# A change to a kernel

A Trainium2 kernel in Tile. Each change is traced through the code before it is run; then its result is given, and at the end why.

## The inputs

From the reference program:

~~~python
kernel_name = 'mk_sandwich_d1_jaxref_r4_d6f964'
~~~

The reference program's inputs, by name, type and shape:

~~~text
L0_attn_x: float32 [4, 1024, 256]
L0_attn_ln1_g: float32 [256]
L0_attn_ln1_b: float32 [256]
L0_attn_wq: float32 [256, 256]
L0_attn_wk: float32 [256, 256]
L0_attn_wv: float32 [256, 256]
L0_attn_wo: float32 [256, 256]
L0_attn_bo: float32 [256]
L0_attn_ln2_g: float32 [256]
L0_attn_ln2_b: float32 [256]
L0_attn_w_ff1: float32 [256, 1024]
L0_attn_b_ff1: float32 [1024]
L0_attn_w_ff2: float32 [1024, 256]
L0_attn_b_ff2: float32 [256]
L0_attn_w_d: float32 [256, 256]
L0_attn_b_d: float32 [256]
L0_ffn_norm_w: float32 [256]
L0_ffn_w1: float32 [1024, 256]
L0_ffn_w3: float32 [1024, 256]
L0_ffn_w2: float32 [256, 1024]
L0_ffn_gate_w: float32 [8, 256]
L0_ffn_a1: float32 [8, 16, 256]
L0_ffn_b1: float32 [8, 1024, 16]
L0_ffn_a3: float32 [8, 16, 256]
L0_ffn_b3: float32 [8, 1024, 16]
L0_ffn_a2: float32 [8, 16, 1024]
L0_ffn_b2: float32 [8, 256, 16]
~~~

## The kernel

This version passes the check below. Lines that stand in the diff are not repeated here, as marked.

~~~python
from contextlib import ExitStack
import concourse.bass as bass
import concourse.tile as tile
from concourse import mybir
from concourse.masks import make_identity
from concourse._compat import with_exitstack
F32 = mybir.dt.float32
U32 = mybir.dt.uint32
AF = mybir.ActivationFunctionType
ALU = mybir.AluOpType
AX = mybir.AxisListType
P = 128
D = 256
DC = D // P
HEADS, DH = 4, 64
FF = 1024
FC = FF // P
E, R = 8, 16
SCALING = 2.0
QK_SCALE = DH ** -0.25
NB, NTOK = 4, 1024
TB = 4
BLK = TB * P
BPB = NTOK // BLK
NBLK = NB * BPB
V_LN1G, V_LN1B, V_LN2G, V_LN2B, V_BFF2, V_NORM, V_BFF1 = 0, 2, 4, 6, 8, 10, 12
@with_exitstack
def sandwich_kernel(
    ctx: ExitStack,
    tc: tile.TileContext,
    x: bass.AP,
    vecs: bass.AP,
    wqv: bass.AP,
    wk: bass.AP,
    wo: bass.AP,
    bo: bass.AP,
    wff1: bass.AP,
    wff2: bass.AP,
    wd: bass.AP,
    bd: bass.AP,
    a13: bass.AP,
    gate: bass.AP,
    w1: bass.AP,
    w3: bass.AP,
    b1: bass.AP,
    b3: bass.AP,
    a2: bass.AP,
    w2: bass.AP,
    b2: bass.AP,
    out: bass.AP,
):
    nc = tc.nc
    PSUM = bass.MemoryType.PSUM
    wp = ctx.enter_context(tc.tile_pool(name="wp", bufs=1))
    sm = ctx.enter_context(tc.tile_pool(name="sm", bufs=2))
    xp = ctx.enter_context(tc.tile_pool(name="xp", bufs=4))
    bp = ctx.enter_context(tc.tile_pool(name="bp", bufs=1))
    big = ctx.enter_context(tc.tile_pool(name="big", bufs=2))
    qp = ctx.enter_context(tc.tile_pool(name="qp", bufs=2))
    mp1 = ctx.enter_context(tc.tile_pool(name="mp1", bufs=1))
    mp2 = ctx.enter_context(tc.tile_pool(name="mp2", bufs=2))
    ps = ctx.enter_context(tc.tile_pool(name="ps", bufs=2, space=PSUM))
    phh = ctx.enter_context(tc.tile_pool(name="phh", bufs=2, space=PSUM))
    pyy = ctx.enter_context(tc.tile_pool(name="pyy", bufs=1, space=PSUM))
    ident = wp.tile([P, P], F32, tag="ident", name="ident")
    make_identity(nc, ident)
    ones = wp.tile([P, P], F32, tag="ones", name="ones")
    nc.gpsimd.memset(ones, 1.0)
    neghalf = wp.tile([P, 2 * TB], F32, tag="neghalf", name="neghalf")
    nc.gpsimd.memset(neghalf, -0.5)
# ... lines 71 to 77 stand in the diff
        nc.gpsimd.memset(t, 0.0)
        cbds.append(t)
    xts = {}
    def tokens(ap, i):
        return ap[i * BLK : (i + 1) * BLK, :].rearrange("(p t) d -> p t d", t=TB)
    def load_x(i):
        xt = xp.tile([P, TB, D], F32, tag="x", name=f"x_{i}")
        nc.sync.dma_start(out=xt, in_=tokens(x, i))
        xts[i] = xt
    def load_w(eng, src, shape, name, pattern=None, **kw):
        t = wp.tile(shape, F32, tag=name, name=name)
        eng.dma_start(out=t, in_=src.rearrange(pattern, **kw) if pattern else src)
        return t
    load_x(0)
    vec = load_w(nc.scalar, vecs, [P, 20], "vec")
    wqv_s = load_w(nc.scalar, wqv, [P, DC, 2 * D], "wqv_s", "(c p) f -> p c f", p=P)
    load_x(1)
    wk_s = load_w(nc.scalar, wk, [P, DC, D], "wk_s", "(c p) f -> p c f", p=P)
    wo_s = load_w(nc.scalar, wo, [P, DC, D], "wo_s", "(c p) f -> p c f", p=P)
    bo_s = load_w(nc.scalar, bo.partition_broadcast(P), [P, D], "bo_s")
    wff2_s = mp1.tile([P, FC, D], F32, tag="actA", name="wff2_s")
    nc.sync.dma_start(out=wff2_s, in_=wff2.rearrange("(c p) f -> p c f", p=P))
    wd_s = load_w(nc.sync, wd, [P, DC, D], "wd_s", "(c p) f -> p c f", p=P)
    bd_s = load_w(nc.sync, bd.partition_broadcast(P), [P, D], "bd_s")
    wff1_s = load_w(nc.sync, wff1, [P, DC, FF], "wff1_s", "(c p) f -> p c f", p=P)
    a13_s = load_w(nc.sync, a13, [P, DC, D], "a13_s", "(c p) f -> p c f", p=P)
    gate_s = load_w(nc.sync, gate, [P, DC, E], "gate_s", "(c p) f -> p c f", p=P)
    w1_s = load_w(nc.sync, w1, [P, DC, FF], "w1_s", "(c p) f -> p c f", p=P)
    b1_s = load_w(nc.sync, b1, [P, FF], "b1_s")
    w3_s = load_w(nc.sync, w3, [P, DC, FF], "w3_s", "(c p) f -> p c f", p=P)
    b3_s = load_w(nc.sync, b3, [P, FF], "b3_s")
# ... lines 109 to 121 stand in the diff
    def flip(out_, in_):
        pe[0] += 2 * P
# ... lines 124 to 143 stand in the diff
        nc.vector.tensor_scalar(a[:, 0, :], mv[:, :, 1], eps, None, ALU.add)
        nc.vector.reciprocal(q, a[:, 0, :])
        nc.vector.tensor_tensor(q, q, mv[:, :, 1], ALU.mult)
        nc.vector.tensor_scalar(a[:, 1, :], q, eps2, None, ALU.add)
# ... lines 148 to 168 stand in the diff
    def prepare_attn():
        bv = small([P, DC], "bv", "bv", 1)
        pv = psum("pv")
        for v in range(DC):
            for c in range(DC):
# ... lines 174 to 187 stand in the diff
        for c in range(DC):
            for h in range(2):
                pt = psum(f"pwt_{c}_{h}")
# ... lines 191 to 197 stand in the diff
                for c in range(DC):
                    mm(pw[:, k * D : (k + 1) * D], wff2T[:, c, (f + k) * P : (f + k + 1) * P],
                       wd_s[:, c, :], c == 0, c == DC - 1)
# ... lines 201 to 215 stand in the diff
            for c in range(DC):
# ... lines 217 to 241 stand in the diff
            hT = blk([P, DC, BLK], "hT", f"hT_{i}")
            def to_h(c, pt):
                nc.scalar.activation(
                    hT[:, c, :], pt, AF.Identity, bias=vcol(V_LN1B, c), scale=vcol(V_LN1G, c)
                )
            yield from transposed(z_t[:, h * TB : (h + 1) * TB, :], f"h{i}", to_h)
            q_t = blk([P, TB, D], f"q{h}", f"q_{i}")
            q_ts.append(q_t)
            for jj in range(0, TB, 2):
                pq = psum(f"pq_{i}_{jj}")
                for j in (jj, jj + 1):
                    for c in range(DC):
                        mm(pq[:, (j - jj) * D : (j - jj + 1) * D], hT[:, c, j * P : (j + 1) * P],
                           wqv_s[:, c, 0:D], c == 0, c == DC - 1)
                q4 = pq.rearrange("p (h d) -> p h d", d=DH)
                qmax = small([P, 2 * HEADS], "qmax", f"qmax_{i}_{jj}")
                nc.vector.tensor_reduce(qmax, q4, AX.X, ALU.max)
                nc.vector.tensor_tensor(
# ... lines 260 to 265 stand in the diff
                for cc in range(DC):
# ... lines 267 to 302 stand in the diff
            for jj in range(0, TB, 2):
                pt = psum(f"pkt_{b}_{h}_{jj}")
                for j in (jj, jj + 1):
                    for c in range(DC):
# ... lines 307 to 324 stand in the diff
                mm(pctx[:, c * P : (c + 1) * P], wqv_s[:, cc, D + c * P : D + (c + 1) * P],
                   zk[:, cc, c * P : (c + 1) * P], cc == 0, cc == DC - 1)
        for c in range(DC):
            for o in (0, DH):
# ... lines 329 to 354 stand in the diff
                for c in range(DC):
                    mm(pa[:, (j - jj) * D : (j - jj + 1) * D], qT[:, c, j * P : (j + 1) * P],
                       mix[:, c, :], c == 0, c == DC - 1)
            nc.vector.tensor_tensor(
# ... lines 359 to 373 stand in the diff
        yield lambda: i - 1 in fed if i else once.done
        gs = [big.tile([P, FC // 2, BLK], F32, tag="big", name=f"g_{i}_{h}") for h in range(2)]
        for f in range(FC):
            pf = psum(f"pf_{i}_{f}")
            for c in range(DC):
                mm(pf, wff1_s[:, c, f * P : (f + 1) * P], h2T[:, c, :], c == 0, c == DC - 1)
# ... lines 380 to 394 stand in the diff
            for c in range(DC):
                mm(py[:, D : 2 * D], h2T[:, c, js], wd_s[:, c, :], c == 0, c == DC - 1)
            for f in range(FC):
                mm(py[:, 0:D], gs[f // 4][:, f % 4, js], wff2d_s[:, f, :], f == 0, f == FC - 1)
            nc.vector.scalar_tensor_tensor(
# ... lines 400 to 422 stand in the diff
            nc.scalar.activation(tT[:, c, :], pt, AF.Copy, scale=vcol(V_NORM, c))
        yield from transposed(t, f"t{i}", to_t)
        turned.add(i)
        pl = psum(f"pl_{i}")
        for j in range(TB):
            for c in range(DC):
                mm(pl[:, j * E : (j + 1) * E], tT[:, c, j * P : (j + 1) * P], gate_s[:, c, :],
# ... lines 430 to 458 stand in the diff
            for j in range(TB):
# ... lines 460 to 475 stand in the diff
            for c in range(DC):
                mm(pu, a13_s[:, c, a * P : (a + 1) * P], tT[:, c, :], c == 0, c == DC - 1)
# ... lines 478 to 490 stand in the diff
        def banks(n):
            return [phh.tile([P, BLK], F32, tag=f"ph{a}", name=f"ph{a}_{i}_{n}") for a in range(2)]
        def base(f):
            ph = banks(f)
            for a, (w, bw) in enumerate(wbs):
                for c in range(DC):
                    mm(ph[a], w[:, c, f * P : (f + 1) * P], tT[:, c, :], c == 0, False)
            return ph
        def inner(f, k, ph):
            for a, (w, bw) in enumerate(wbs):
                mm(ph[a], bw[:, f * P : (f + 1) * P], us[a][:, k, :], False, True,
# ... lines 502 to 526 stand in the diff
        po = banks("o")
        def share(j):
            return po[j // 2][:, j % 2 * D : (j % 2 + 1) * D]
        def up(j, f):
            mm(share(j), halves[f // 4][:, f % 4, j * P : (j + 1) * P], w2_s[:, f, :],
               j % 2 == 0 and f == 0, False, skip_group_check=True)
        def finish(jj):
            for j in (jj, jj + 1):
                mm(share(j), ym[0][:, j * P : (j + 1) * P], b2_s, False, j % 2 == 1, skip_group_check=True)
# ... lines 536 to 599 stand in the diff
            h = next(self.steps, None)
            took = now() - began
            self.left -= took
            if h is None:
                self.done, self.left = True, 0.0
# ... lines 605 to 615 stand in the diff
            for b in range(NB)
        ]
# ... lines 618 to 659 stand in the diff
    import concourse.bacc as _bacc
    import concourse.tile as _tile
    from concourse import mybir as _mybir
    from concourse.bass_utils import run_bass_kernel_spmd as _run
    g = {n[3:]: _np.asarray(v) for n, v in inputs.items()}
    shape = g["attn_x"].shape
    laid = {
        "x": g["attn_x"].reshape(NB * NTOK, D),
        "vecs": _np.concatenate([g[n].reshape(-1, P).T for n in _VECS], axis=1),
        "wqv": _np.concatenate([g["attn_wq"], g["attn_wv"]], axis=1),
        "wk": g["attn_wk"],
        "wo": g["attn_wo"],
        "bo": g["attn_bo"],
        "wff1": g["attn_w_ff1"],
        "wff2": g["attn_w_ff2"],
        "wd": g["attn_w_d"],
        "bd": g["attn_b_d"],
        "a13": _np.concatenate([g["ffn_a1"].reshape(E * R, D), g["ffn_a3"].reshape(E * R, D)], axis=0).T,
        "gate": g["ffn_gate_w"].T,
        "w1": g["ffn_w1"].T,
        "w3": g["ffn_w3"].T,
        "b1": g["ffn_b1"].transpose(0, 2, 1).reshape(E * R, FF),
        "b3": g["ffn_b3"].transpose(0, 2, 1).reshape(E * R, FF),
        "a2": g["ffn_a2"].reshape(E * R, FF).T,
        "w2": g["ffn_w2"].T,
        "b2": g["ffn_b2"].transpose(0, 2, 1).reshape(E * R, D),
    }
    nc = _bacc.Bacc("TRN2", target_bir_lowering=False, num_devices=1)
    arrays, args = {}, []
    for name, a in laid.items():
        a = _np.ascontiguousarray(a)
        arrays[f"in_{name}_dram"] = a
        args.append(nc.dram_tensor(f"in_{name}_dram", a.shape, _mybir.dt.from_np(a.dtype), kind="ExternalInput").ap())
    args.append(nc.dram_tensor("out_0_dram", (NB * NTOK, D), F32, kind="ExternalOutput").ap())
    with _tile.TileContext(nc) as tc:
        sandwich_kernel(tc, *args)
    r = _run(nc, [arrays], core_ids=[0])
    return r.results[0]["out_0_dram"].reshape(shape)
~~~

## The check

Each version is built for the chip and then run in the instruction-level simulator with its race detector on. The run must end, and the outputs must be finite and agree with the reference within bounds. A version can fail by a data race, a semaphore race, a deadlock, NaN or inf, wrong values, a read of memory that it has not written, or a refusal by the build. The simulator fills memory that was never written with NaN and refuses most reads of bytes that still belong to an earlier tile. Tile gives a tile its slot at its first write; tiles of one tag take their slots in the order in which the code first writes them, while other ready work may be reordered; a deadlock over slots is found when the kernel is built.

## Change 1, to the kernel above

~~~diff
--- before.py
+++ after.py
@@ -71,7 +71,7 @@
     eidx = wp.tile([P, E, R], F32, tag="eidx", name="eidx")
     for e in range(E):
         nc.gpsimd.memset(eidx[:, e, :], float(e))
-    eidx_f = eidx.rearrange("p e r -> p (e r)")
+    eidx_b = eidx.rearrange("p e r -> p (e r)").unsqueeze(1).to_broadcast([P, TB, P])
     cbds = []
     for c in range(DC):
         t = wp.tile([P, P], F32, tag=f"cbd{c}", name=f"cbd{c}")
@@ -109,13 +109,33 @@
     a2_s = load_w(nc.sync, a2, [P, FC, P], "a2_s", "(c p) f -> p c f", p=P)
     w2_s = load_w(nc.sync, w2, [P, FC, D], "w2_s", "(c p) f -> p c f", p=P)
     b2_s = load_w(nc.sync, b2, [P, D], "b2_s")
+    free = {"V": 0.0, "A": 0.0, "G": 0.0}
+    pe, idle = [0.0], [0.0]
+    slots, last = [0.0, 0.0], [0]
+    def now():
+        return pe[0] / 2400.0 + idle[0]
+    def plan(engine, cost, after):
+        free[engine] = max(free[engine], now(), after) + cost
+        return free[engine] + 0.1
+    def V(cost, after=0.0):
+        return plan("V", cost, after)
+    def A(cost, after=0.0):
+        return plan("A", cost, after)
+    def G(cost, after=0.0):
+        return plan("G", cost, after)
+    def calm():
+        return free["V"] - 0.5
     def psum(name):
+        last[0] = slots.index(min(slots))
+        slots[last[0]] = 1e9
         return ps.tile([P, BLK], F32, tag="ps", name=name)
+    def read_out(end, slot=None):
+        slots[last[0] if slot is None else slot] = end
+        return end
     def blk(shape, tag, name):
         return bp.tile(shape, F32, tag=tag, name=name)
     def small(shape, tag, name, bufs=None):
         return sm.tile(shape, F32, tag=tag, name=name, **({"bufs": bufs} if bufs else {}))
-    pe = [0.0]
     def mm(out_, lhsT, rhs, start, stop, **kw):
         pe[0] += 4 * max(rhs.shape[-1], 64)
         nc.tensor.matmul(out_, lhsT=lhsT, rhs=rhs, start=start, stop=stop, **kw)
@@ -124,20 +144,22 @@
         nc.tensor.transpose(out_, in_, ident)
     def vcol(v, c):
         return vec[:, v + c : v + c + 1]
-    def stats(t, name, bufs=2):
-        st = small([P, TB, 6], "st", f"st_{name}")
-        mv = small([P, TB, 2], "mv" if bufs == 2 else "mvl", f"mv_{name}", bufs)
-        for j in range(TB):
+    def tiles(name):
+        return (small([P, TB, 6], "st", f"st_{name}", 6),
+                small([P, TB, 2], f"mv{name[:2]}", f"mv_{name}", 5))
+    def stats(t, st, mv, js, after=0.0):
+        for j in js:
             nc.vector.bn_stats(out=st[:, j, :], in_=t[:, j, :])
             nc.vector.bn_aggr(out=mv[:, j, :], in_=st[:, j, :])
-        return mv
-    def rsqrt(mv, eps, name):
-        a = small([P, TB], "rsa", f"rsa_{name}", 4)
-        r = small([P, TB], "rs", f"rs_{name}", 4)
+            end = V(0.57, after)
+        return end
+    def rsqrt(mv, eps, name, after=0.0):
+        a = small([P, TB], "rsa", f"rsa_{name}", 6)
+        r = small([P, TB], "rs", f"rs_{name}", 6)
         nc.vector.tensor_scalar(a, mv[:, :, 1], eps, None, ALU.add)
         nc.gpsimd.tensor_tensor(r, a, neghalf[:, 0:TB], ALU.pow)
-        return a, r
-    def rsqrt2(mv, eps, eps2, name, tag):
+        return a, r, G(1.0, V(0.15, after))
+    def rsqrt2(mv, eps, eps2, name, tag, after=0.0):
         a = small([P, 2, TB], "r2a", f"r2a_{name}", 4)
         q = small([P, TB], "r2q", f"r2q_{name}", 4)
         r = small([P, 2, TB], tag, f"r2_{name}", 6)
@@ -148,21 +170,35 @@
         nc.gpsimd.tensor_tensor(
             r.rearrange("p a t -> p (a t)"), a.rearrange("p a t -> p (a t)"), neghalf, ALU.pow
         )
-        nc.vector.tensor_tensor(r[:, 1, :], r[:, 1, :], r[:, 0, :], ALU.mult)
-        return r
-    def normalize(dst, src, mv, r):
-        for j in range(TB):
-            nc.vector.tensor_scalar(
-                dst[:, j, :], src[:, j, :], mv[:, j, 0:1], r[:, j : j + 1],
-                ALU.subtract, ALU.mult,
-            )
+        return r, G(1.0, V(0.6, after))
+    def less_mean(mv, r, name):
+        m = small([P, TB], "lm", f"lm_{name}", 6)
+        nc.vector.scalar_tensor_tensor(m, mv[:, :, 0], -1.0, r, ALU.mult, ALU.mult)
+        return m, V(0.15)
+    def normalize(dst, src, mv, r, lm, lm_end, who):
+        ends = []
+        for j, w in enumerate(who):
+            if w == "V":
+                nc.vector.tensor_scalar(
+                    dst[:, j, :], src[:, j, :], mv[:, j, 0:1], r[:, j : j + 1],
+                    ALU.subtract, ALU.mult,
+                )
+                ends.append(V(0.41))
+            else:
+                nc.scalar.activation(
+                    dst[:, j, :], src[:, j, :], AF.Identity, bias=lm[:, j : j + 1],
+                    scale=r[:, j : j + 1],
+                )
+                ends.append(A(0.4, lm_end))
+        return max(ends)
     def transposed(src, name, evacuate):
         for c in range(DC):
             pt = psum(f"pt_{name}_{c}")
             for j in range(TB):
                 flip(pt[:, j * P : (j + 1) * P], src[:, j, c * P : (c + 1) * P])
             evacuate(c, pt)
-            yield 1.2 * c
+            end = read_out(A(0.6, now() + 0.2))
+            yield end if c == DC - 1 else 0.0
     wff2d_s = wp.tile([P, FC, D], F32, tag="wff2d", name="wff2d")
     bff1_s = wp.tile([P, FC], F32, tag="bff1", name="bff1")
     cs_s = wp.tile([P, D], F32, tag="cs", name="cs")
@@ -174,14 +210,18 @@
                 mm(pv[:, v : v + 1], wqv_s[:, c, D + v * P : D + (v + 1) * P], vcol(V_LN1B, c),
                    c == 0, c == DC - 1)
         nc.vector.tensor_copy(bv, pv[:, 0:DC])
+        yield read_out(V(0.15, now() + 0.2))
         pw = psum("pw")
         for v in range(DC):
             mm(pw[:, 0:D], bv[:, v : v + 1].to_broadcast([P, P]), wo_s[:, v, :], v == 0, v == DC - 1)
         nc.vector.tensor_tensor(bo_s, bo_s, pw[:, 0:D], ALU.add)
+        nc.vector.tensor_scalar(bo_s, bo_s, 1.0 / HEADS, None, ALU.mult)
+        read_out(V(0.8, now() + 0.2))
         for c in range(DC):
             nc.vector.tensor_scalar(
                 wqv_s[:, c, D : 2 * D], wqv_s[:, c, D : 2 * D], vcol(V_LN1G, c), None, ALU.mult
             )
+            V(0.41)
         yield 0.0
     def prepare_ff():
         wff2T = mp1.tile([P, DC, FF], F32, tag="actB", name="wff2T")
@@ -191,7 +231,8 @@
                 for j in range(4):
                     flip(pt[:, j * P : (j + 1) * P], wff2_s[:, h * 4 + j, c * P : (c + 1) * P])
                 nc.scalar.copy(wff2T[:, c, h * BLK : (h + 1) * BLK], pt)
-                yield 0.5
+                e = read_out(A(0.6, now() + 0.2))
+                yield e if c + h == 2 else 0.0
         for f in range(0, FC, 2):
             pw = psum(f"pwd_{f}")
             for k in range(2):
@@ -201,15 +242,18 @@
             nc.vector.tensor_copy(
                 wff2d_s[:, f : f + 2, :].rearrange("p f d -> p (f d)"), pw
             )
+            read_out(V(0.6, now() + 0.2))
             yield (lambda: 0 in asked) if f == 2 else 0.0
         pw = psum("pbd")
         for c in range(DC):
             mm(pw[:, 0:D], vcol(V_BFF2, c).to_broadcast([P, P]), wd_s[:, c, :], c == 0, c == DC - 1)
         nc.vector.tensor_tensor(bd_s, bd_s, pw[:, 0:D], ALU.add)
+        read_out(V(0.4, now() + 0.2))
         pw = psum("pcs")
         for c in range(DC):
             mm(pw[:, 0:D], ones, wd_s[:, c, :], c == 0, c == DC - 1)
         nc.vector.tensor_copy(cs_s, pw[:, 0:D])
+        read_out(V(0.4, now() + 0.2))
         yield 0.0
         pw = psum("pbf")
         for f in range(FC):
@@ -217,25 +261,38 @@
                 mm(pw[:, f : f + 1], wff1_s[:, c, f * P : (f + 1) * P], vcol(V_LN2B, c),
                    c == 0, c == DC - 1)
         nc.vector.tensor_tensor(bff1_s, vec[:, V_BFF1 : V_BFF1 + FC], pw[:, 0:FC], ALU.add)
+        read_out(V(0.15, now() + 0.2))
         for c in range(DC):
             nc.vector.tensor_scalar(
                 wff1_s[:, c, :], wff1_s[:, c, :], vcol(V_LN2G, c), None, ALU.mult
             )
+            V(1.2)
         yield 0.0
     qTs, norms, mixes, asked = {}, {}, {}, set()
     def front(b):
         z_t = big.tile([P, BPB * TB, D], F32, tag="big", name=f"z_{b}")
         k_t = big.tile([P, DC, NTOK], F32, tag="big", name=f"k_{b}")
         kmax = small([P, DC, BPB], "kmax", f"kmax_{b}")
+        rs = []
         for h in range(BPB):
             i = b * BPB + h
             if i not in xts:
                 load_x(i)
-            mv = stats(xts[i], f"x{i}", 5)
-            r = rsqrt2(mv, 1e-5, 1e-5, f"x{i}", "r2x")
+            st, mv = tiles(f"in{i}")
+            for js in ((0, 1), (2, 3)):
+                stats(xts[i], st, mv, js)
+                yield calm()
+            rs.append((mv, *rsqrt2(mv, 1e-5, 1e-5, f"x{i}", "r2x")))
+        for h in range(BPB):
+            i = b * BPB + h
+            mv, r, end = rs[h]
+            yield end
+            rr = small([P, TB], "rr", f"rr_x{i}")
+            nc.vector.tensor_tensor(rr, r[:, 0, :], r[:, 1, :], ALU.mult)
+            lm, e = less_mean(mv, rr, f"z{i}")
             norms[i] = (mv, r)
-            normalize(z_t[:, h * TB : (h + 1) * TB, :], xts[i], mv, r[:, 1, :])
-        yield 9.0
+            zs = normalize(z_t[:, h * TB : (h + 1) * TB, :], xts[i], mv, rr, lm, e, "VVAA")
+        yield zs
         q_ts = []
         for h in range(BPB):
             i = b * BPB + h
@@ -260,6 +317,7 @@
                     q_t[:, jj : jj + 2, :].rearrange("p t (h d) -> p (t h) d", h=HEADS), q4,
                     qmax.unsqueeze(2).to_broadcast([P, 2 * HEADS, DH]), ALU.subtract,
                 )
+                qs = read_out(V(1.37, now() + 0.2))
                 yield 0.0
             for c in range(DC):
                 pk = psum(f"pk_{i}_{c}")
@@ -267,36 +325,45 @@
                     mm(pk, wk_s[:, cc, c * P : (c + 1) * P], hT[:, cc, :], cc == 0, cc == DC - 1)
                 nc.vector.tensor_reduce(kmax[:, c, h : h + 1], pk, AX.X, ALU.max)
                 nc.scalar.copy(k_t[:, c, h * BLK : (h + 1) * BLK], pk)
+                read_out(max(V(0.7, now() + 0.2), A(0.6, now() + 0.2)))
                 yield 0.0
             qf = q_t.rearrange("p t d -> p (t d)")
             nc.scalar.activation(qf, qf, AF.Exp, scale=QK_SCALE)
-            q16 = q_t.rearrange("p t (h d) -> p (t h) d", h=HEADS)
+            qe = A(1.2, qs)
+            if h == 0:
+                later = qe
+        asked.add(b)
+        kbias = small([P, DC], "kbias", f"kbias_{b}")
+        nc.vector.tensor_reduce(kbias, kmax, AX.X, ALU.max)
+        nc.vector.tensor_scalar(kbias, kbias, -QK_SCALE, None, ALU.mult)
+        kb = V(0.4)
+        ksum = small([P, DC], "ksum", f"ksum_{b}")
+        for c in range(DC):
+            nc.scalar.activation(
+                k_t[:, c, :], k_t[:, c, :], AF.Exp, bias=kbias[:, c : c + 1],
+                scale=QK_SCALE, accum_out=ksum[:, c : c + 1],
+            )
+            ke = A(1.2, kb)
+        for h in range(BPB):
+            i = b * BPB + h
+            yield max(later, calm()) if h == 0 else max(qe, calm())
+            q16 = q_ts[h].rearrange("p t (h d) -> p (t h) d", h=HEADS)
             qsum = small([P, TB * HEADS], "qsum", f"qsum_{i}")
             nc.vector.tensor_reduce(qsum, q16, AX.X, ALU.add)
             nc.vector.reciprocal(qsum, qsum)
             nc.vector.tensor_tensor(
                 q16, q16, qsum.unsqueeze(2).to_broadcast([P, TB * HEADS, DH]), ALU.mult
             )
-        asked.add(b)
-        yield 1.5
-        kbias = small([P, DC], "kbias", f"kbias_{b}")
-        nc.vector.tensor_reduce(kbias, kmax, AX.X, ALU.max)
-        nc.vector.tensor_scalar(kbias, kbias, -QK_SCALE, None, ALU.mult)
-        ksum = small([P, DC], "ksum", f"ksum_{b}")
-        for c in range(DC):
-            nc.scalar.activation(
-                k_t[:, c, :], k_t[:, c, :], AF.Exp, bias=kbias[:, c : c + 1],
-                scale=QK_SCALE, accum_out=ksum[:, c : c + 1],
-            )
-        nc.vector.reciprocal(ksum, ksum)
-        for h in range(BPB):
-            i = b * BPB + h
+            yield V(2.6)
             qT = qp.tile([P, DC, BLK], F32, tag="qT", name=f"qT_{i}")
             qTs[i] = qT
             def to_q(c, pt):
                 nc.scalar.copy(qT[:, c, :], pt)
-            for _ in transposed(q_ts[h], f"q{i}", to_q):
-                yield 3.0 if h == 0 else 0.0
+            for end in transposed(q_ts[h], f"q{i}", to_q):
+                yield 0.0
+        nc.vector.reciprocal(ksum, ksum)
+        V(0.15)
+        yield ke
         kts = []
         for h in range(BPB):
             kt = blk([P, TB, D], ("hT", "q0")[h], f"kt_{b}_{h}")
@@ -307,18 +374,22 @@
                         flip(pt[:, (j - jj) * D + c * P : (j - jj) * D + (c + 1) * P],
                              k_t[:, c, h * BLK + j * P : h * BLK + (j + 1) * P])
                 nc.scalar.copy(kt[:, jj : jj + 2, :].rearrange("p t d -> p (t d)"), pt)
-                yield 0.5
+                end = read_out(A(0.6, now() + 0.2))
+                yield 0.0
             kts.append(kt)
+        yield end
         zk = mix = mp1.tile([P, DC, D], F32, tag="mix", name=f"mix_{b}")
         for c in range(DC):
             pz = psum(f"pz_{b}_{c}")
+            slot = last[0]
             for n in range(BPB * TB):
                 mm(pz[:, 0:D], z_t[:, n, c * P : (c + 1) * P], kts[n // TB][:, n % TB, :],
                    n == 0, n == BPB * TB - 1)
                 if n % TB == TB - 1 and n < BPB * TB - 1:
                     yield 0.0
             nc.vector.tensor_copy(zk[:, c, :], pz[:, 0:D])
-            yield 1.0 * c
+            end = read_out(V(0.35, now() + 0.2), slot)
+            yield end if c else 0.0
         pctx = psum(f"pctx_{b}")
         for c in range(DC):
             for cc in range(DC):
@@ -329,26 +400,27 @@
                 nc.vector.tensor_copy(
                     cbds[c][o : o + DH, o : o + DH], pctx[o : o + DH, c * P + o : c * P + o + DH]
                 )
-        yield 1.6
+        yield read_out(V(0.9, now() + 0.2))
         pmix = psum(f"pmix_{b}")
         for c in range(DC):
             mm(pmix[:, c * D : (c + 1) * D], cbds[c], wo_s[:, c, :], True, True)
         for c in range(DC):
-            nc.vector.tensor_scalar(
-                mix[:, c, :], pmix[:, c * D : (c + 1) * D], ksum[:, c : c + 1], None, ALU.mult
-            )
+            nc.vector.scalar_tensor_tensor(
+                mix[:, c, :], pmix[:, c * D : (c + 1) * D], ksum[:, c : c + 1], bo_s,
+                ALU.mult, ALU.add,
+            )
+        end = read_out(V(0.9, now() + 0.2))
         mixes[b] = mix
-        yield 1.8
-    begun, fed, turned, ys = set(), set(), set(), {}
+        yield end
+    begun, fed, turned = set(), set(), set()
     def middle(i):
         xt, qT, mix = xts[i], qTs[i], mixes[i // BPB]
         mv, r = norms[i]
         x1 = blk([P, TB, D], "q1" if i == 1 else "x1", f"x1_{i}")
-        normalize(x1, xt, mv, r[:, 0, :])
-        nc.gpsimd.tensor_tensor(
-            x1, x1, bo_s.unsqueeze(1).to_broadcast([P, TB, D]), ALU.add
-        )
-        yield 0.0
+        lm, e = less_mean(mv, r[:, 0, :], f"x{i}")
+        x1e = normalize(x1, xt, mv, r[:, 0, :], lm, e, "AAAA")
+        yield x1e - 1.5
+        st, mv = tiles(f"x1_{i}")
         for jj in range(0, TB, 2):
             pa = psum(f"pa_{i}_{jj}")
             for j in (jj, jj + 1):
@@ -359,15 +431,20 @@
                 x1[:, jj : jj + 2, :].rearrange("p t d -> p (t d)"), pa,
                 x1[:, jj : jj + 2, :].rearrange("p t d -> p (t d)"), ALU.add,
             )
-            yield 8.0 * (jj > 0)
-        mv = stats(x1, f"x1_{i}")
-        a, r = rsqrt(mv, 1e-5, f"x1_{i}")
+            e = read_out(V(0.69, now() + 0.2))
+            e = stats(x1, st, mv, (jj, jj + 1), e)
+            yield 0.0
+        a, r, e = rsqrt(mv, 1e-5, f"x1_{i}")
+        yield e
         std = small([P, TB], "std", f"std_{i}")
         nc.vector.tensor_tensor(std, a, r, ALU.mult)
-        normalize(x1, x1, mv, r)
-        h2T = blk([P, DC, BLK], "h2T", f"h2T_{i}")
+        V(0.15)
+        lm, e = less_mean(mv, r, f"x1_{i}")
+        x1e = normalize(x1, x1, mv, r, lm, e, "VVAA")
+        h2T = blk([P, DC, BLK], "hT", f"h2T_{i}")
         def to_h2(c, pt):
             nc.scalar.copy(h2T[:, c, :], pt)
+        yield x1e
         yield lambda: i != 1 or 0 in fed
         yield from transposed(x1, f"h2_{i}", to_h2)
         begun.add(i)
@@ -380,15 +457,18 @@
             nc.scalar.activation(
                 gs[f // 4][:, f % 4, :], pf, AF.Gelu_apprx_tanh, bias=bff1_s[:, f : f + 1]
             )
-            yield 0.8 * (f == FC - 1)
-        yield lambda: i == 0 or i - 1 in turned
-        y = blk([P, TB, D], "y", f"y_{i}")
-        for j in range(TB):
-            nc.vector.scalar_tensor_tensor(
-                y[:, j, :], cs_s, mv[:, j, 0:1], bd_s, ALU.mult, ALU.add
-            )
-        yst = small([P, TB, 6], "st", f"st_y_{i}")
-        ymv = small([P, TB, 2], "mv", f"mv_y_{i}")
+            end = read_out(A(0.7, now() + 0.2))
+            if f == 3:
+                yield lambda: i == 0 or i - 1 in turned
+                y = blk([P, TB, D], "y", f"y_{i}")
+            if f > 3:
+                nc.vector.scalar_tensor_tensor(
+                    y[:, f - 4, :], cs_s, mv[:, f - 4, 0:1], bd_s, ALU.mult, ALU.add
+                )
+                V(0.55)
+            yield 0.0
+        yield end
+        st, mv = tiles(f"y_{i}")
         for j in range(TB):
             js = slice(j * P, (j + 1) * P)
             py = psum(f"py_{i}_{j}")
@@ -400,23 +480,34 @@
                 y[:, j, :], py[:, D : 2 * D], std[:, j : j + 1], y[:, j, :], ALU.mult, ALU.add
             )
             nc.vector.tensor_tensor(y[:, j, :], y[:, j, :], py[:, 0:D], ALU.add)
-            nc.vector.bn_stats(out=yst[:, j, :], in_=y[:, j, :])
-            nc.vector.bn_aggr(out=ymv[:, j, :], in_=yst[:, j, :])
+            read_out(V(0.9, now() + 0.2))
+            stats(y, st, mv, (j,))
             if j < TB - 1:
                 yield 0.0
         fed.add(i)
-        a, r = rsqrt(ymv, 1e-5, f"y_{i}")
-        normalize(y, y, ymv, r)
-        nc.vector.tensor_tensor(xt, xt, y, ALU.add)
-        ys[i] = y
+        a, r, e = rsqrt(mv, 1e-5, f"y_{i}")
+        yield e
+        lm, e = less_mean(mv, r, f"y_{i}")
+        e = normalize(y, y, mv, r, lm, e, "VVAA")
+        yield e - 0.4
+        st, mv = tiles(f"x3_{i}")
+        for jj in range(0, TB, 2):
+            nc.vector.tensor_tensor(
+                xt[:, jj : jj + 2, :], xt[:, jj : jj + 2, :], y[:, jj : jj + 2, :], ALU.add
+            )
+            V(0.65, e)
+            stats(xt, st, mv, (jj, jj + 1))
+            yield calm()
+        r, e = rsqrt2(mv, 1e-5, 1e-6, f"x3_{i}", "r2t")
+        yield e
+        rr = small([P, TB], "rr", f"rr_x3_{i}")
+        nc.vector.tensor_tensor(rr, r[:, 0, :], r[:, 1, :], ALU.mult)
+        V(0.15)
+        lm, e = less_mean(mv, rr, f"x3_{i}")
+        yield normalize(y, xt, mv, rr, lm, e, "VVAA")
+        yield from route(i, y)
     moe = {}
-    def route(i):
-        xt = xts[i]
-        mv = stats(xt, f"x3_{i}")
-        r = rsqrt2(mv, 1e-5, 1e-6, f"x3_{i}", "r2t")
-        t = ys[i]
-        normalize(t, xt, mv, r[:, 1, :])
-        yield 15.0
+    def route(i, t):
         yield lambda: i < 2 or i - 2 in ended
         tT = mp2.tile([P, DC, BLK], F32, tag="tT", name=f"tT_{i}")
         def to_t(c, pt):
@@ -430,29 +521,33 @@
                    c == 0, c == DC - 1)
         lg = small([P, TB, E], "lg", f"lg_{i}")
         nc.vector.tensor_copy(lg.rearrange("p t e -> p (t e)"), pl[:, 0 : TB * E])
+        read_out(V(0.15, now() + 0.2))
         top = small([P, TB, 8], "top", f"top_{i}")
         at = sm.tile([P, TB, 8], U32, tag="at", name=f"at_{i}")
         for j in range(TB):
             nc.vector.max(out=top[:, j, :], in_=lg[:, j, :])
             nc.vector.max_index(out=at[:, j, :], in_max=top[:, j, :], in_values=lg[:, j, :])
+            V(0.3)
+        den = small([P, TB], "den", f"den_{i}")
+        nc.vector.tensor_tensor(den, top[:, :, 1], top[:, :, 0], ALU.subtract)
+        nc.scalar.activation(den, den, AF.Tanh, scale=0.5)
+        d = A(0.2, V(0.15))
         atf = small([P, TB, 8], "atf", f"atf_{i}")
         nc.vector.tensor_copy(atf, at)
-        ex = small([P, TB], "ex", f"ex_{i}")
-        nc.vector.tensor_tensor(ex, top[:, :, 1], top[:, :, 0], ALU.subtract)
-        nc.scalar.activation(ex, ex, AF.Exp)
-        den = small([P, TB], "den", f"den_{i}")
-        nc.vector.tensor_scalar(den, ex, 1.0, None, ALU.add)
-        nc.vector.reciprocal(den, den)
-        nc.vector.tensor_tensor(den, den, ex, ALU.mult)
-        sels = []
+        V(0.15)
+        sels, ends = [], []
         for k in range(2):
             sel = mp1.tile([P, TB, P], F32, tag=f"sel{k}", name=f"sel_{i}_{k}")
-            for j in range(TB):
-                nc.vector.tensor_scalar(
-                    sel[:, j, :], eidx_f, atf[:, j, k : k + 1], None, ALU.is_equal
-                )
+            nc.vector.tensor_tensor(
+                sel, eidx_b, atf[:, :, k : k + 1].to_broadcast([P, TB, P]), ALU.is_equal
+            )
             sels.append(sel)
-        yield 9.0
+            ends.append(V(0.69))
+            if k == 0:
+                yield calm()
+        nc.vector.tensor_scalar(den, den, 0.5, 0.5, ALU.mult, ALU.add)
+        d = V(0.15, d)
+        yield ends[0]
         masks = []
         for k in range(2):
             pm = psum(f"pm{k}_{i}")
@@ -460,16 +555,19 @@
                 flip(pm[:, j * P : (j + 1) * P], sels[k][:, j, :])
             m = mp2.tile([P, BLK], F32, tag=f"m{k}", name=f"m{k}_{i}")
             nc.scalar.activation(m, pm, AF.Copy, scale=SCALING)
+            e = read_out(A(0.6, now() + 0.2))
             masks.append(m)
-            yield 0.0
+            yield max(ends[1], d)
+        dm = mp1.tile([P, BLK], F32, tag="sel0", name=f"dm_{i}")
+        nc.vector.tensor_tensor(dm, masks[1], masks[0], ALU.subtract)
+        V(0.69, e)
         pm = psum(f"pmw_{i}")
         for j in range(TB):
             flip(pm[:, j * P : (j + 1) * P], den[:, j : j + 1].to_broadcast([P, P]))
         wt = mp2.tile([P, BLK], F32, tag="wt", name=f"wt_{i}")
         nc.scalar.copy(wt, pm)
-        dm = mp1.tile([P, BLK], F32, tag="sel0", name=f"dm_{i}")
-        nc.gpsimd.tensor_tensor(dm, masks[1], masks[0], ALU.subtract)
-        yield 1.5
+        read_out(A(0.6, now() + 0.2))
+        yield 0.0
         us = []
         for a in range(2):
             pu = psum(f"pu_{i}_{a}")
@@ -478,13 +576,14 @@
             u = mp2.tile([P, 2, BLK], F32, tag=f"u{a}", name=f"u{a}_{i}")
             nc.vector.tensor_tensor(u[:, 0, :], pu, masks[0], ALU.mult)
             nc.vector.tensor_tensor(u[:, 1, :], pu, dm, ALU.mult)
+            e = read_out(V(1.38, now() + 0.2))
             us.append(u)
-            yield 1.6 * a
-        moe[i] = (tT, masks, wt, us)
+            yield 0.0
+        moe[i] = (tT, masks, wt, us, e)
     ended = set()
     def experts(i):
         xt = xts[i]
-        tT, masks, wt, us = moe[i]
+        tT, masks, wt, us, ready = moe[i]
         halves = [mp1.tile([P, FC // 2, BLK], F32, tag=t, name=f"{t}_{i}") for t in ("actA", "actB")]
         py = [pyy.tile([P, BLK], F32, tag=f"pya{k}", name=f"pya{k}_{i}") for k in range(2)]
         wbs = ((w1_s, b1_s), (w3_s, b3_s))
@@ -502,25 +601,28 @@
                    **({"skip_group_check": True} if k else {}))
             th = mp2.tile([P, BLK], F32, tag="th", name=f"th_{i}_{f}_{k}")
             nc.scalar.activation(th, ph[0], AF.Tanh, scale=0.5)
+            e = A(0.6, now() + 0.2)
             nc.vector.scalar_tensor_tensor(th, th, 1.0, ph[0], ALU.add, ALU.mult)
             act = mp2.tile([P, BLK], F32, tag=f"act{k}", name=f"act{k}_{i}_{f}")
             nc.vector.tensor_tensor(act, th, ph[1], ALU.mult)
-            return act
+            return act, V(1.38, e)
         def down(f, acts):
             for k in range(2):
                 mm(py[k], a2_s[:, f, :], acts[k], f == 0, f == FC - 1)
         pend, ph = None, base(0)
+        yield ready
         for f in range(FC):
-            a0 = inner(f, 0, ph)
+            a0, e = inner(f, 0, ph)
             nxt = base(f + 1) if f < FC - 1 else None
-            yield 0.0
-            a1 = inner(f, 1, ph)
+            yield e
+            a1, e = inner(f, 1, ph)
             if f:
                 down(f - 1, pend)
             ac = halves[f // 4][:, f % 4, :]
             nc.gpsimd.tensor_tensor(ac, a1, a0, ALU.subtract)
             nc.gpsimd.tensor_tensor(ac, ac, wt, ALU.mult)
             nc.gpsimd.tensor_tensor(ac, ac, a0, ALU.add)
+            G(3.8, e)
             pend, ph = (a0, a1), nxt
             yield 0.0
         o = tT.rearrange("p c n -> p (c n)").rearrange("p (t d) -> p t d", d=D)
@@ -536,64 +638,80 @@
             nc.scalar.activation(
                 o[:, jj : jj + 2, :].rearrange("p t d -> p (t d)"), po[jj // 2], AF.Copy, scale=0.5
             )
+            A(0.6, now() + 0.2)
         def end(jj, n):
-            st = small([P, TB, 6], "st", f"st_o_{i}_{jj}")
-            mv = small([P, TB, 2], "mv", f"mv_o_{i}_{jj}")
-            a = small([P, TB], "rsa", f"rsa_o_{i}_{jj}", 4)
-            r = small([P, TB], "rs", f"rs_o_{i}_{jj}", 4)
+            st = small([P, TB, 6], "st", f"st_o_{i}_{jj}", 6)
+            mv = small([P, TB, 2], "mvo", f"mv_o_{i}_{jj}", 4)
+            a = small([P, TB], "rsa", f"rsa_o_{i}_{jj}", 6)
+            r = small([P, TB], "rs", f"rs_o_{i}_{jj}", 6)
             for j in range(n):
                 nc.vector.bn_stats(out=st[:, j, :], in_=o[:, jj + j, :])
                 nc.vector.bn_aggr(out=mv[:, j, :], in_=st[:, j, :])
+                V(0.57, free["A"])
+                if j == 1 and n == TB:
+                    yield calm()
             nc.vector.tensor_scalar(a[:, 0:n], mv[:, 0:n, 1], 1e-5, None, ALU.add)
             nc.gpsimd.tensor_tensor(r[:, 0:n], a[:, 0:n], neghalf[:, 0:n], ALU.pow)
-            for j in range(n):
-                nc.vector.tensor_scalar(
-                    o[:, jj + j, :], o[:, jj + j, :], mv[:, j, 0:1], r[:, j : j + 1],
-                    ALU.subtract, ALU.mult,
+            yield G(1.0, V(0.15))
+            m = small([P, TB], "lm", f"lm_o_{i}_{jj}", 6)
+            nc.vector.scalar_tensor_tensor(m[:, 0:n], mv[:, 0:n, 0], -1.0, r[:, 0:n], ALU.mult, ALU.mult)
+            e = V(0.15)
+            if n == TB:
+                e = normalize(o, o, mv, r, m, e, "AAAA")
+                yield e
+                nc.gpsimd.tensor_tensor(xt, xt, o, ALU.add)
+                G(2.4)
+                nc.sync.dma_start(out=tokens(out, i), in_=xt)
+            else:
+                for j in range(n):
+                    nc.vector.tensor_scalar(
+                        o[:, jj + j, :], o[:, jj + j, :], mv[:, j, 0:1], r[:, j : j + 1],
+                        ALU.subtract, ALU.mult,
+                    )
+                nc.vector.tensor_tensor(
+                    xt[:, jj : jj + n, :], xt[:, jj : jj + n, :], o[:, jj : jj + n, :], ALU.add
                 )
-            eng = nc.gpsimd if n == TB else nc.vector
-            eng.tensor_tensor(xt[:, jj : jj + n, :], xt[:, jj : jj + n, :], o[:, jj : jj + n, :], ALU.add)
-            nc.sync.dma_start(out=tokens(out, i)[:, jj : jj + n, :], in_=xt[:, jj : jj + n, :])
+                V(1.5)
+                nc.sync.dma_start(out=tokens(out, i)[:, jj : jj + n, :], in_=xt[:, jj : jj + n, :])
+            yield 0.0
         for j in range(2):
             for f in range(FC - 1):
                 up(j, f)
-        yield 0.0
+            yield 0.0
+        yield e
         down(FC - 1, pend)
         ym = [mp2.tile([P, BLK], F32, tag="th", name=f"ym{k}_{i}") for k in range(2)]
         for k in range(2):
             nc.vector.tensor_tensor(ym[k], py[k], masks[k], ALU.mult)
+            V(0.69, now() + 0.2)
         nc.vector.tensor_tensor(ym[1], ym[1], ym[0], ALU.subtract)
         nc.vector.tensor_tensor(ym[1], ym[1], wt, ALU.mult)
         nc.vector.tensor_tensor(ym[0], ym[0], ym[1], ALU.add)
+        e = V(2.1)
         for j in range(2):
             up(j, FC - 1)
         for f in range(FC):
             up(2, f)
-        yield 0.0
+        yield e
         finish(0)
         if i == NBLK - 1:
-            end(0, 2)
+            closing.append(Stream(always, 0.0, lambda: end(0, 2)))
         for f in range(FC):
             up(3, f)
         finish(2)
-        if i == NBLK - 1:
-            end(2, 2)
-        else:
-            end(0, TB)
         ended.add(i)
+        closing.append(Stream(always, 0.0, lambda: end(2, 2) if i == NBLK - 1 else end(0, TB)))
     FRONT, MIDDLE, ROUTE, EXPERTS = 27.4, 35.1, 6.4, 83.6
-    idle = [0.0]
-    def now():
-        return pe[0] / 2400.0 + idle[0]
+    closing = []
     class Stream:
         def __init__(self, may, cost, *gs):
             self.steps = (h for g in gs for h in g())
             self.may, self.left = may, cost
             self.ready, self.done = 0.0, False
         def can(self):
-            if self.done or not self.may():
+            if self.done or not self.may() or min(slots) > now() + 0.2:
                 return False
-            self.may = lambda: True
+            self.may = always
             return self.ready <= now()
         def step(self):
             began = now()
@@ -605,11 +723,12 @@
             elif callable(h):
                 self.may = h
             else:
-                self.ready = now() + h
+                self.ready = h
             return took
     def always():
         return True
-    with tc.manual_schedule(engines={mybir.EngineType.PE}):
+    EN = mybir.EngineType
+    with tc.manual_schedule(engines={EN.PE, EN.DVE, EN.Activation, EN.Pool}):
         fronts = [
             Stream(lambda b=b: b == 0 or b * BPB - 1 in fed, FRONT,
                    *([prepare_attn] if b == 0 else []), lambda b=b: front(b))
@@ -618,42 +737,54 @@
         once = Stream(always, 0.0, prepare_ff)
         blocks = [
             Stream(lambda n=n: n // BPB in mixes and (n < 2 or n - 1 in begun), MIDDLE + ROUTE,
-                   lambda n=n: middle(n), lambda n=n: route(n))
+                   lambda n=n: middle(n))
             for n in range(NBLK)
         ]
         def sides(i):
+            yield from closing
             for n in range(max(i + 1, 0), min(i + 3, NBLK)):
                 if n % BPB == 0:
                     yield fronts[n // BPB]
                 yield blocks[n]
             if i < 0:
                 yield once
+        def side(i):
+            return next((s for s in sides(i) if s.can()), None)
+        def wait(i, main=None):
+            at = [s.ready for s in [*sides(i), *([main] if main else [])] if not s.done]
+            at.append(min(slots) - 0.2)
+            idle[0] += max(min((t for t in at if t > now()), default=now()) - now(), 0.05)
         while not blocks[0].done:
-            s = next((s for s in sides(-1) if s.can()), None)
+            s = side(-1)
             if s:
                 s.step()
             else:
-                idle[0] += 0.1
+                wait(-1)
         for i in range(NBLK):
-            main, credit, total = Stream(always, EXPERTS, lambda: experts(i)), 0.0, EXPERTS
+            main, credit = Stream(always, EXPERTS, lambda: experts(i)), 0.0
             while not main.done:
-                s = next((s for s in sides(i) if s.can()), None) if credit >= 0.0 else None
+                s = side(i) if credit >= 0.0 or main.ready > now() else None
                 if s:
                     credit -= s.step()
-                    continue
-                rest = sum(s.left for s in fronts + blocks if not s.done)
-                rate = rest / max(main.left + EXPERTS * (NBLK - 2 - i), 10.0)
-                if i + 1 < NBLK:
-                    rate = max(rate, sum(
-                        s.left for s in [fronts[(i + 1) // BPB], blocks[i + 1]] if not s.done
-                    ) / max(main.left - 20.0, 5.0))
-                credit = min(credit, 3.0) + rate * main.step()
+                elif main.ready <= now():
+                    rest = sum(s.left for s in fronts + blocks if not s.done)
+                    rate = rest / max(main.left + EXPERTS * (NBLK - 2 - i), 10.0)
+                    if i + 1 < NBLK:
+                        rate = max(rate, sum(
+                            s.left for s in [fronts[(i + 1) // BPB], blocks[i + 1]] if not s.done
+                        ) / max(main.left - 20.0, 5.0))
+                    credit = min(credit, 3.0) + rate * main.step()
+                else:
+                    wait(i, main)
             while i + 1 < NBLK and not blocks[i + 1].done:
-                s = next((s for s in sides(i) if s.can()), None)
+                s = side(i)
                 if s:
                     s.step()
                 else:
-                    idle[0] += 0.1
+                    wait(i)
+        for s in closing:
+            while not s.done:
+                s.step()
 _VECS = ["attn_ln1_g", "attn_ln1_b", "attn_ln2_g", "attn_ln2_b", "attn_b_ff2", "ffn_norm_w", "attn_b_ff1"]
 def kernel(**inputs):
     import numpy as _np
~~~

### Trace

1. Inventory, in diff order.
- `eidx_f` becomes a broadcast `eidx_b` of [P, TB, P].
- A clock model is added: `free`, `slots`, `plan`, `read_out`. `psum` marks one of two model slots 1e9.
- `stats` takes `st` and `mv` from `tiles` (tags `st` bufs 6, `mvin`/`mvx1`/`mvy_`/`mvx3` bufs 5). `rsa` and `rs` go to 6.
- `rsqrt2` drops its product. `less_mean` (tag `lm`) is new, and `normalize` is split over DVE and ACT.
- `prepare_attn` scales `bo_s` by 1/4, and `mix` adds `bo_s`.
- `front`: the `rr` product, the k exponential moved before the q sums, the `ksum` reciprocal moved later.
- `middle`: no `bo_s` add, `h2T` on tag `hT`, `y` seeded inside the ff loop, the x3 part pulled in, and `route(i, y)`.
- `route`: `den` through Tanh, one-instruction `sel`, `dm` on DVE.
- `experts`: sleeps added, and `end` turned into a `closing` stream after `ended.add(i)`.
- The manual order covers PE, DVE, ACT and Pool.

2. What does the new manual order demand? Four engines now follow code order. A cycle over a slot therefore needs a tile's first write placed in code before the last access of the tile whose slot it takes. The interleaving of generators decides that, so each tag is tested this way.

3. Can the Python driver itself spin? `psum` sets `slots[last[0]] = 1e9`, and `can` needs `min(slots) <= now() + 0.2`. Each psum needs a `read_out`. Pairs: pv, pw, pwt, pwd, pbd, pcs, pbf, pq, pk, every `transposed` pt, pkt, pctx, pmix, pa, pf, py, pl, pm, pmw, pu. All are in the same step as their psum. pz yields while held, but it stores `slot = last[0]` and releases with it. Only one front runs at a time, so one slot keeps moving. `wait` advances by at least 0.05. No endless loop.

4. Is `h2T` on `hT` (bp, bufs=1) safe? Users are hT_i and kt_b_0 in front(b), and h2T_i from its transposes to the last py.
- front(b) opens when `b * BPB - 1 in fed`, and `fed.add(i)` follows the last py. Block 2b needs `mixes[b]`, set after the last pz read of kt. Front against blocks is ordered.
- Pair 0/1: `yield lambda: i != 1 or 0 in fed` gates it.
- Pair 2/3: block 3 may start at `2 in begun`. Block 2 then yields 0.0 through ff and stands ahead of block 3 in `sides`. Its `i - 1 in turned` holds, since sides(1) exists only after block 1 is done. The one sleep is `yield end`, about 1 us. Block 3 needs its x1 normalize, two pa steps, the rsqrt sleep and the x1e sleep before its flips. Then the first three of block 2's four py steps yield 0.0, and the fourth runs on through `fed.add(i)`. The h2T_3 write falls after fed(2). Pairs 4/5 and 6/7 are the same.

5. Other bufs=1 tags.
- `y`: y_i is first written at f=4, after `i - 1 in turned`, which follows the last flip of t_{i-1}.
- `q1` for x1_1: q_1 is flipped before mixes[0], and q_3 comes after 1 in fed.
- kt_b_1 on `q0` follows both q transposes.
- `mix`: mix_b's first write is in front(b), after fed(2b-1), past the last pa.
- `dm` on `sel0` is written after the pm0 flips read sel_0.
- `big` (2): g_i waits for fed(i-1), and z_b, k_b for fed(2b-1).

6. Small tags. `rr` and `lm` are written and read inside one step. `std` (2) has at most two blocks live. `st` (6): while st_x1 of block 3 is half filled, block 2 can start st_y and st_x3 and a closing adds one, which stays below six. `mvin` (5) holds two per front, and middle reads them before the next front opens. `r2x` has 6.

7. Does the bias still add up? mix = pmix*ksum + bo/4 on every one of the 256 rows. q16 is divided by its sum per head, so each token's q sums to 1 over each of four heads, and pa gains 4 * bo/4 = bo. `bo_s` already includes the pw term before the `1.0 / HEADS` scaling. The ksum reciprocal is issued before `pmix` is read. Equal.

8. The other algebra. z uses rr = r0*r1, the old r[:,1]; x1 uses r0. The ACT form r*x + (-mean*r) equals (x-mean)*r, as ScalarE computes func(scale*in+bias). The old `den` is ex/(1+ex) = sigmoid(top1-top0), and 0.5*tanh(0.5d)+0.5 is the same. The `y` seed reads `mv` before it is rebound by `tiles(f"y_{i}")`. x3 adds y before y is overwritten as t.

9. Operands. `sel` takes two SBUF inputs of [P, TB, P], both at partition 0. The `mix` instruction has only pmix in PSUM, so the one-PSUM-input limit on VectorE in the Trainium skill's PSUM page holds. Pool touches only SBUF. `atf` is copied before sel, and `den` is finished before pmw.

10. SBUF growth: st +384 B, four mv tags and mvo about +0.5 KiB net, lm 6*32 B, the rest similar. The `h2T` tag gives back 4 KiB. No increase.

11. The closing stream. `ended.add(i)` now precedes the reads of `o`, which is tT_i, and the add into `xt`. Can route(i+2) write tT_{i+2} (bufs=2) first? It waits on `i - 2 in ended`, that is ended(i). A closing comes first in `sides` but sleeps for several microseconds in all (statistics, pow, four ACT passes). The cycle needs block i+2 parked at that gate when experts(i) ends, or reaching it while the closing still sleeps. Credit: rest after block 0 is 3*27.4 + 7*41.5 = 372.7 over 585, rate 0.64, about 53 us per experts.
- i=0: block 2 parked needs 41.5+27.4+35.1 = 104 against 53.
- i=1: 145 against about 110.
- i=3: 256 against about 213.
- i=5: 366 against about 320.
At this average rate the margin is 35 us or more. Side steps taken while `main.ready > now()` erode it, yet they drive credit negative, and main's sleeps are a few microseconds after `e`. After ended(i), block i+1 is normally done and block i+2 is far from its flips.

12. `xt` in the same window: x_{i+4} (xp, 4) reuses x_i. Front(2) loads x_5 over x_1. It is reached in sides(2) at the earliest, with 3 in fed, which has the same margin to the end of closing(1). Normally block 3 is still mid-way there.

13. The last block. end(0, 2) is appended after finish(0) and end(2, 2) after finish(2). Each reads only its own rows of `o` and `mvo` (4). The final `for s in closing` drains both. The loop variables inside `end` are local, and `i` stays 7.

14. PSUM po/ph: base(f+1) is taken before inner(f,1) with phh bufs=2, and ph_{f-1} is already read by th and act in code order. `yield ready` only delays. ym on `th` (2) follows th_7_1.

15. Weighing. The arithmetic matches, every model slot is released, and the shared tags are gated by fed, turned, begun and mixes. The riskiest new access is the late read of `o` (tT_i) by the closing stream. It is closed by `yield from closing` coming first and by the credit lag of a block, not by a hard gate. If that lag were lost, the result would be a slot deadlock at build. The forecast is a pass.

Verdict before the run: it passes the check (chance of passing: 77 in 100).

### Result

The version passed the check. It also gave the right result on a Trainium2 chip.

## Why change 1 passed

A near version deadlocked:

~~~text
DeadlockException: Deadlock detected!
Tile mv_o_5_0_4682 (needed by I-4686, InstBNStatsAggregate from kernel.py::649) is waiting for a slot of tag 'mv' of pool 'sm' (bufs=2); all of that tag's slots are held by mv_x1_7_4580, mv_x3_6_4617.
If the tiles on a line above must be live at the same time, raise bufs= for their tag or give some of them another tag.
  line 825, in kernel: with _tile.TileContext(nc) as tc:
~~~

From that version to this one (the hunks that bear on the fault; 5 others are left out):

~~~diff
--- before.py
+++ after.py
@@ -145,7 +145,7 @@
     def vcol(v, c):
         return vec[:, v + c : v + c + 1]
-    def tiles(name, bufs=2):
-        return (small([P, TB, 6], "st", f"st_{name}"),
-                small([P, TB, 2], "mv" if bufs == 2 else "mvl", f"mv_{name}", bufs))
+    def tiles(name):
+        return (small([P, TB, 6], "st", f"st_{name}", 6),
+                small([P, TB, 2], f"mv{name[:2]}", f"mv_{name}", 5))
     def stats(t, st, mv, js, after=0.0):
         for j in js:
@@ -641,8 +641,8 @@
             A(0.6, now() + 0.2)
         def end(jj, n):
-            st = small([P, TB, 6], "st", f"st_o_{i}_{jj}")
-            mv = small([P, TB, 2], "mv", f"mv_o_{i}_{jj}")
-            a = small([P, TB], "rsa", f"rsa_o_{i}_{jj}", 4)
-            r = small([P, TB], "rs", f"rs_o_{i}_{jj}", 4)
+            st = small([P, TB, 6], "st", f"st_o_{i}_{jj}", 6)
+            mv = small([P, TB, 2], "mvo", f"mv_o_{i}_{jj}", 4)
+            a = small([P, TB], "rsa", f"rsa_o_{i}_{jj}", 6)
+            r = small([P, TB], "rs", f"rs_o_{i}_{jj}", 6)
             for j in range(n):
                 nc.vector.bn_stats(out=st[:, j, :], in_=o[:, jj + j, :])
~~~

The rule comes from the code and the message. DVE, ACT, Pool and PE now each follow code order, so a tile whose slot must be freed needs its last reader placed before the next tile's first write if that reader is on the same engine or waits for work behind that write.

The easiest break is the late closing stream. `end` starts after `ended.add(i)`, when later blocks are suspended between `stats` and the reads of `mv`. The near version gave `mv_x1`, `mv_y`, `mv_x3` and `mv_o` one tag, `mv`, with 2 slots. Its message shows `mv_x1_7` and `mv_x3_6` holding both while `mv_o_5_0` waits at a BNStatsAggregate.

Block 6 had likely yielded before `normalize(y, xt, mv, rr, ...)`. Block 7's `mv` stays needed until `cs_s, mv[:, f - 4, 0:1]`. Both readers likely follow I-4686 in the fixed order, which closes the cycle.

This version names `f"mv{name[:2]}"` with 5 slots per stage, and `"mvo"` with 4. A closing therefore never competes with x1 or x3 statistics for an `mv` slot; `st`, `rsa`, `rs` and `lm` are still shared. The larger `st`, `rsa` and `rs` counts give room for the same overlap; whether each was needed is not run. The old kernel wrote and read `mv_o` and `mv_x3` inside single steps, in `end` and `route`, and only PE was ordered by hand.

The trace in hindsight. Steps 2 and 6 carry the slot rule, but step 6 counts only `mvin` among the mv tags. It never counts `mvx1`, `mvx3` and `mvo`, the place where the near version failed, and step 15 ranks the read of `o` as riskiest instead.

Step 11 has no support for "block i+1 is normally done", and the near version speaks against it: its message shows `mv_x3_6` live when `mv_o_5_0` is first written, so block 6 was not done there. Its sums recount correctly (372.7; 104; 145.5; 255.9; 366.3), but the margin rests on a cost estimate, a guess. Step 12 leans on the same guess.

The build settles that no slot cycle exists in the order actually emitted; the chip run settles the values there.

To carry over. When a manual order covers more engines and generators yield between a statistic's write and its read, count for each pool tag the tiles live across all suspended streams, including a newly deferred closing stream.
